# A change to a kernel

A Trainium2 kernel in raw Bass. Each change is traced through the code before it is run; then its result is given, and at the end why.

## The inputs

From the reference program:

~~~python
kernel_name = 'mk_decoder_preln_d2_seqx_r4_66af73'
~~~

The reference program's inputs, by name, type and shape:

~~~text
x: float32 [4, 512, 256]
ctx_1024: float32 [4, 512, 256]
L0_attn_W_attn: float32 [768, 256]
L0_attn_b_attn: float32 [768]
L0_attn_W_proj: float32 [256, 256]
L0_attn_b_proj: float32 [256]
L0_ffn_router_w: float32 [8, 256]
L0_ffn_experts_bias: float32 [8]
L0_ffn_w1: float32 [8, 256, 512]
L0_ffn_w3: float32 [8, 256, 512]
L0_ffn_w2: float32 [8, 512, 256]
L0_ffn_sw1: float32 [1, 256, 512]
L0_ffn_sw3: float32 [1, 256, 512]
L0_ffn_sw2: float32 [1, 512, 256]
L1_attn_W_qkv: float32 [768, 256]
L1_attn_b_qkv: float32 [768]
L1_attn_W_out: float32 [256, 256]
L1_attn_b_out: float32 [256]
L1_xattn_Wq: float32 [256, 256]
L1_xattn_bq: float32 [256]
L1_xattn_Wkv: float32 [256, 512]
L1_xattn_bkv: float32 [512]
L1_xattn_Wo: float32 [256, 256]
L1_xattn_bo: float32 [256]
L1_ffn_gate_w: float32 [8, 256]
L1_ffn_w1: float32 [8, 1024, 256]
L1_ffn_w2: float32 [8, 256, 1024]
L1_ffn_w3: float32 [8, 1024, 256]
~~~

## The kernel

This version passes the check below. Parts that the changes do not touch are left out, as marked.

~~~python
from contextlib import ExitStack
import numpy as np
import concourse.bass as bass
from concourse import mybir
F32 = mybir.dt.float32
F32R = mybir.dt.float32r
BF16 = mybir.dt.bfloat16
I32 = mybir.dt.int32
U32 = mybir.dt.uint32
ALU = mybir.AluOpType
ACT = mybir.ActivationFunctionType
AX = mybir.AxisListType
P = 128
B, T, D = 4, 512, 256
NT = T // P
CC = D // P
H, HD = 16, 16
# ... lines 18 to 23 left out
class Steps:
    def __init__(self, sem, per):
        self.sem, self.per = sem, per
    def begin(self, eng):
        eng.sem_inc(self.sem, self.per)
    def count(self, b, step):
        return (b + 1) * self.per + step + 1
    def wait(self, eng, b, step):
        eng.wait_ge(self.sem, self.count(b, step))
def wait_all(eng, *waits):
    values = [s.count(b, step) for s, b, step in waits]
    for v in values:
        eng.compute_val(v)
    for (s, _, _), v in zip(waits, values):
        eng.wait_ge(s.sem, v)
# ... lines 39 to 42 left out
def attention_slot(b, g, nxt, prev, kind):
    cross = kind == "cross"
    last = (b, g - 1) if g else (prev, NG - 1)
    maxima = (b, g + 2) if g < 2 else (nxt, g - 2)
    rows = (b, g + 1) if g < 3 else (nxt, 0)
# ... lines 48 to 53 left out
        if nxt is not None and j in rests:
# ... lines 55 to 85 left out
        if nxt is not None and j in preps:
# ... lines 87 to 121 left out
def run_attention(eng, kind, do):
    def steps(schedule):
        for kind, b, g, j in schedule:
            if kind in do:
                do[kind](b, g, j)
    steps(attention_prologue(kind))
    for b in range(B):
        for g in range(NG):
            steps(attention_slot(b, g, b + 1 if b + 1 < B else None, b - 1 if b else None, kind))
    steps(attention_tail(B - 1, kind))
def attention(nc, tag, x, const, w, kind):
    cross, causal = kind == "cross", kind == "causal"
    with ExitStack() as ctx:
        def sb(name, shape, dt=F32):
            return ctx.enter_context(nc.sbuf_tensor(f"{tag}_sb_{name}", shape, dt))
        def ps(name, shape, dt=F32):
            return ctx.enter_context(nc.psum_tensor(f"{tag}_{name}", shape, dt))
        def sem(name):
            sems.append(nc.alloc_semaphore(name=f"{tag}_{name}"))
            return sems[-1]
        def steps(name, per):
            return Steps(sem(name), per)
        sems = []
        ctx.callback(nc.all_engine_barrier)
        ctx.callback(nc.clear_and_free_semaphores, sems)
# ... lines 147 to 151 left out
        stats = sb("stats", [P, NT, 6])
        mv = sb("mv", [P, NT, 2])
        rstd = sb("rstd", [P, 2, NT])
        xn = sb("xn", [P, NT, D])
        xnT = sb("xnT", [P, CC, T])
# ... lines 157 to 174 left out
        nothing = sb("nothing", [P, 1])
# ... lines 176 to 186 left out
        ln_stats = steps("ln_stats", 2 * NT)
        ln_rstd = steps("ln_rstd", 2)
        xn_done = steps("xn_done", NT)
# ... lines 190 to 216 left out
        TURNS = 8 * NG * each
        turns = [n % 3 for n in range(TURNS)]
# ... lines 219 to 224 left out
        def scores_read(eng, b, turn):
            for n in range(turn - 1, turn - TURNS, -1):
# ... lines 227 to 229 left out
                if n % each == 0:
                    if not isinstance(of, int) or of >= 0:
                        exp_done.wait(eng, of, 8 * slot + j)
                        return
                else:
                    if slot >= 2:
                        of = of + 1
                    if not isinstance(of, int) or 0 <= of < B:
                        a_max.wait(eng, of, 8 * ((slot + 2) % NG) + j)
# ... lines 239 to 241 left out
        def stacks_wait(eng, b, i):
            if isinstance(b, int) and b == 0:
                return
            for g in (2 * (i % 2), 2 * (i % 2) + 1):
                eng.wait_ge((stacked if i < 2 else kstacked)[g], b * STACKED)
# ... lines 247 to 251 left out
        def in_part(part, chunk, p, e):
            at = 32 * (p % 4) + 16 * e
            return part[at:at + 16, chunk, :].bitcast(F32)
        def in_stack(st, p, e, n):
            at = 64 * e + 16 * n
# ... lines 257 to 259 left out
        def _(sp):
# ... lines 261 to 263 left out
            sp.dma_start(bv[:, :], w["bv"] if cross else w["bv"].to_broadcast([P, D])).then_inc(w_in, 16)
            sp.dma_start(bo[:, :], w["bo"].to_broadcast([P, D])).then_inc(w_in, 16)
            def context_in(b, *_):
# ... lines 267 to 269 left out
            def stack(b, g, _):
                hg = g // 2
                wait_all(sp, (hi_done, b, hg), (lo_done, b, hg), (s_ready, b - 1, 8 * g + 7))
                for p in (2 * g, 2 * g + 1):
                    for e in range(2):
                        for n, part in enumerate((hi, lo, hi)):
                            sp.dma_start(in_stack(qst, p, e, n), in_part(part, hg, p, e)).then_inc(stacked[g], 16)
            def rows(b, g, _):
                row_read.wait(sp, b, g)
# ... lines 279 to 285 stand in the diff
            k_free.begin(pool)
            x_biased.begin(pool)
            if not cross:
                vaug_done.begin(pool)
            def ln(b, *_):
                ln_stats.wait(pool, b, 2 * NT - 1)
                xn_done.wait(pool, b - 1, NT - 1)
                pool.tensor_tensor(rstd[:, 0, :], mv[:, :, 1], const["eps"][:, :], ALU.add).then_inc(ln_rstd.sem, 1)
                ln_rstd.wait(pool, b, 0)
                pool.tensor_tensor(rstd[:, 1, :], rstd[:, 0, :], const["minus_half"][:, :], ALU.pow
                                   ).then_inc(ln_rstd.sem, 1)
# ... lines 297 to 303 left out
            def stack(b, g, _):
# ... lines 305 to 314 left out
            def bias(b, *_):
                if b == 0:
                    pool.wait_ge(w_in, NW * 16)
                xn_done.wait(pool, b, NT - 1)
# ... lines 319 to 333 left out
        def _(dve):
# ... lines 335 to 337 left out
            def ln(b, *_):
                if causal and isinstance(b, int) and b == 1:
                    dve.wait_ge(const["x_in"], 16)
                ln_stats.wait(dve, b - 1, 2 * NT - 1)
                for t in range(NT):
                    dve.bn_stats(stats[:, t, :], x[:, bass.ds(b * NT + t, 1), :]).then_inc(ln_stats.sem, 1)
                ln_stats.wait(dve, b, NT - 1)
                ln_rstd.wait(dve, b - 1, 1)
                xn_done.wait(dve, b - 1, NT - 1)
                dve.memset(nothing[:, :], 0.0)
                for t in range(NT):
                    dve.bn_aggr(mv[:, t, :], stats[:, t, :]).then_inc(ln_stats.sem, 1)
            def normal(b, *_):
                ln_stats.wait(dve, b, 2 * NT - 1)
                ln_rstd.wait(dve, b, 1)
                m_ready.wait(dve, b - 1, 1)
                for t in range(NT):
                    dve.tensor_scalar(xn[:, t, :], x[:, bass.ds(b * NT + t, 1), :], mv[:, t, 0:1],
                                      rstd[:, 1, t:t + 1], ALU.subtract, ALU.mult).then_inc(xn_done.sem, 1)
# ... lines 357 to 389 left out
            def invert(b, g, _):
# ... lines 391 to 393 left out
                dve.reciprocal(rz[:, :, :], by_query[:, :, :, HD]).then_inc(z_read.sem, 1)
# ... lines 395 to 416 left out
            def scale_v(b, g, kt):
# ... lines 418 to 423 left out
                dve.reciprocal(rzsum[:, :, :], zsum[:, n % 4:n % 4 + 2, :]).then_inc(rz_done.sem, 1)
                rz_done.wait(dve, b, w)
                pv_done.wait(dve, b - 1, w)
                at = HD * (g % 2)
                dve.tensor_tensor(vaug[:, kt, GH * g:GH * g + GH, at:at + HD],
# ... lines 429 to 431 left out
                                  ALU.mult).then_inc(vaug_done.sem, 1)
# ... lines 433 to 439 left out
        def _(act):
            for s in (m_act, row_read, hi_done, exp_done, o_copied) + (() if cross else (oT_copied,)):
                s.begin(act)
            def prep(b, use, _):
                m_ready.wait(act, b, use) if not 2 <= use < 6 else None
                if use < 2:
                    act.activation(xnT[:, use, :], m_ps[:, :], ACT.Copy).then_inc(m_act.sem, 1)
# ... lines 447 to 493 left out
        def _(pe):
# ... lines 495 to 502 left out
            def prep(b, use, _):
                reader, step = reads_m(use)
                take_m(reader, b, step)
                if use < 2:
                    xn_done.wait(pe, b, NT - 1)
# ... lines 508 to 521 left out
                else:
                    src = ctxT if cross else xnT
                    for t in (2 * (use - 6), 2 * (use - 6) + 1):
                        at = m_ps[:, (t % 2) * D:(t % 2 + 1) * D]
# ... lines 526 to 531 left out
            def scores_by_query(b, g, j):
# ... lines 533 to 539 left out
                at = scores[turns[turn]]
                for e in range(2):
                    rows = slice(64 * e, 64 * e + 48)
# ... lines 543 to 547 left out
            def masked(at, mask):
                for half in range(2):
                    for e in range(2):
                        rows = slice(64 * e, 64 * e + 64)
# ... lines 552 to 560 left out
            def scores_by_key(b, g, j):
# ... lines 562 to 569 left out
                c0, at = first_col(kt), scores[turns[turn]]
                for e in range(2):
                    rows = slice(64 * e, 64 * e + (48 if cross else 49))
# ... lines 573 to 620 left out
def load_constants(nc, ctx, x, inputs):
    const = {}
    def sb(name, shape, dt=F32):
        const[name] = ctx.enter_context(nc.sbuf_tensor(f"const_{name}", shape, dt))
        return const[name]
    ident, rope, ones = sb("ident", [P, P]), sb("rope", [P, T]), sb("ones", [P, P])
    minus_half, eps = sb("minus_half", [P, NT]), sb("eps", [P, NT])
# ... lines 628 to 640 stand in the diff
        @block.sync
        def _(sp):
            xs = inputs["x"].rearrange("b (t p) d -> p (b t) d", p=P)
            sp.dma_start(x[:, 0:NT, :], xs[:, 0:NT, :]).then_inc(loaded, 16)
            sp.dma_start(ident[:, :], inputs["ident"]).then_inc(loaded, 16)
# ... lines 646 to 665 stand in the diff
        def sb(name, shape, dt=F32):
            return ctx.enter_context(nc.sbuf_tensor(f"{tag}_sb_{name}", shape, dt))
        def ps(name, shape, dt=F32):
            return ctx.enter_context(nc.psum_tensor(f"{tag}_{name}", shape, dt))
        def steps(name, per):
            return Steps(ctx.enter_context(nc.semaphore(f"{tag}_{name}")), per)
        FC = T // P
        stats = sb("stats", [P, NT, 6])
        mv = sb("mv", [P, NT, 2])
        rstd = sb("rstd", [P, 2, NT])
        xn = sb("xn", [P, NT, D])
        xnT = sb("xnT", [P, CC, T])
# ... lines 678 to 681 left out
        nothing = sb("nothing", [P, 1])
        t_ps = ps("t_ps", [P, CC, T])
        g_ps = ps("g_ps", [P, FC, T])
        y_ps = ps("y_ps", [P, 2, 2, D])
        ctxT_in = ctx.enter_context(nc.semaphore(f"{tag}_ctxT_in"))
        ctxN_in = ctx.enter_context(nc.semaphore(f"{tag}_ctxN_in"))
        ln_stats = steps("ln_stats", 2 * NT)
        ln_rstd = steps("ln_rstd", 2)
        xn_done = steps("xn_done", NT)
        t_ready = steps("t_ready", CC)
# ... lines 692 to 698 left out
        def run(eng, do):
# ... lines 700 to 704 left out
            def body(b, nxt):
                step("IN", b)
                step("G", b)
                if nxt is not None:
                    step("LN", nxt)
                step("Y", b, 0)
                if nxt is not None:
                    step("T", nxt)
                step("Y", b, 1)
            batch_body(eng, B, body)
        @block.sync
        def _(sp):
            def context_in(b):
                wait_all(sp, (g_ready, b - 1, FC - 1))
# ... lines 719 to 729 left out
        def _(dve):
            for s in (ln_stats, xn_done, t_read, h_done, x_added):
                s.begin(dve)
            def gate(b):
                for f in range(FC):
                    g_gelu.wait(dve, b, f)
                    y_ready.wait(dve, b - 1, 1)
                    dve.tensor_tensor(h[:, f, :], g_ps[:, f, :], gelu[:, f, :], ALU.mult).then_inc(h_done.sem, 1)
            def add(b, j):
                y_ready.wait(dve, b, j)
                xs = x[:, bass.ds(b * NT + 2 * j, 2), :]
                dve.tensor_tensor(xs, y_ps[:, j, :, :], xs, ALU.add).then_inc(x_added.sem, 1)
            def transposed(b):
                for c in range(CC):
                    t_ready.wait(dve, b, c)
                    g_ready.wait(dve, b - 1, FC - 1)
                    dve.tensor_copy(xnT[:, c, :], t_ps[:, c, :]).then_inc(t_read.sem, 1)
# ... lines 747 to 759 left out
        def _(pe):
            for s in (t_ready, g_ready, y_ready):
                s.begin(pe)
            def transpose(b):
                xn_done.wait(pe, b, NT - 1)
                for c in range(CC):
# ... lines 766 to 769 left out
                    ins.then_inc(t_ready.sem, 1)
            def hidden(b):
                pe.wait_ge(ctxT_in, (b + 1) * 16)
                t_read.wait(pe, b, CC - 1)
# ... lines 774 to 779 left out
            def output(b, j):
                if j == 0:
                    pe.wait_ge(ctxN_in, (b + 1) * 16)
                    h_done.wait(pe, b, FC - 1)
# ... lines 784 to 790 left out
def inverse_deviation(pool, b, mv, rstd, const, ln_stats, ln_rstd, xn_done):
    ln_stats.wait(pool, b, 2 * NT - 1)
    xn_done.wait(pool, b - 1, NT - 1)
    pool.tensor_tensor(rstd[:, 0, :], mv[:, :, 1], const["eps"][:, :], ALU.add).then_inc(ln_rstd.sem, 1)
    ln_rstd.wait(pool, b, 0)
    pool.tensor_tensor(rstd[:, 1, :], rstd[:, 0, :], const["minus_half"][:, :], ALU.pow).then_inc(ln_rstd.sem, 1)
def normalise(dve, b, x, stats, mv, rstd, xn, nothing, ln_stats, ln_rstd, xn_done, xn_read, last_read):
    ln_stats.wait(dve, b - 1, 2 * NT - 1)
    for t in range(NT):
        dve.bn_stats(stats[:, t, :], x[:, bass.ds(b * NT + t, 1), :]).then_inc(ln_stats.sem, 1)
    ln_stats.wait(dve, b, NT - 1)
    ln_rstd.wait(dve, b - 1, 1)
    xn_done.wait(dve, b - 1, NT - 1)
    dve.memset(nothing[:, :], 0.0)
    for t in range(NT):
        dve.bn_aggr(mv[:, t, :], stats[:, t, :]).then_inc(ln_stats.sem, 1)
    ln_stats.wait(dve, b, 2 * NT - 1)
    ln_rstd.wait(dve, b, 1)
    if xn_read is not None:
        xn_read.wait(dve, b - 1, last_read)
    for t in range(NT):
        dve.tensor_scalar(xn[:, t, :], x[:, bass.ds(b * NT + t, 1), :], mv[:, t, 0:1],
                          rstd[:, 1, t:t + 1], ALU.subtract, ALU.mult).then_inc(xn_done.sem, 1)
# ... lines 814 to 821 stand in the diff
        def sb(name, shape, dt=F32):
# ... lines 823 to 831 stand in the diff
        hi1, lo1, hi3, lo3 = (sb(n, [P, 2, CC, width], F32R) for n in ("hi1", "lo1", "hi3", "lo3"))
# ... lines 833 to 839 stand in the diff
                sp.dma_start(raw13[:, n, :, cols],
                             w[name][bass.ds(e, 1), :, cols].rearrange("o (c p) f -> p (o c) f", p=P)
                             ).then_inc(w13_in[f], 16)
        def load_w2(sp, k, e):
            sp.dma_start(raw2[:, k % n2, :, :], w["w2"][bass.ds(e, 1)].rearrange("o (c p) d -> p (o c) d", p=P)
                         ).then_inc(w2_in[k % n2], 16)
# ... lines 846 to 858 stand in the diff
        def ps(name, shape):
            return ctx.enter_context(nc.psum_tensor(f"{tag}_{name}", shape, F32))
        def sem(name):
            return ctx.enter_context(nc.semaphore(f"{tag}_{name}"))
        stats = sb("stats", [P, NT, 6])
        mv = sb("mv", [P, NT, 2])
        rstd = sb("rstd", [P, 2, NT])
        nothing = sb("nothing", [P, 1])
        router = sb("router", [P, CC, E])
        rbias = sb("rbias", [P, E])
        r = {n: sb(n, [P, NTILE, E]) for n in ("lg", "eq", "cand", "oh0", "oh1", "l2", "ab", "df", "keep",
# ... lines 870 to 875 stand in the diff
        expert_f = sb("expert_f", [P, NBLK])
        t_ps = ps("t_ps", [P, CC, T])
        l_ps = ps("l_ps", [P, NTILE, E])
        rank_ps = ps("rank_ps", [P, NTILE, E])
        count_ps = ps("count_ps", [P, E])
        ln_stats = Steps(sem("ln_stats"), 2 * NT)
        ln_rstd = Steps(sem("ln_rstd"), 2)
        xn_done = Steps(sem("xn_done"), NT)
        t_ready = Steps(sem("t_ready"), CC)
        t_read = Steps(sem("t_read"), CC)
        router_in = sem("router_in")
        logits_ready = sem("logits_ready")
        routed = sem("routed")
# ... lines 889 to 894 stand in the diff
            sp.dma_start(router[:, :, :], w["router"].rearrange("(c p) e -> p c e", p=P)).then_inc(router_in, 16)
            sp.dma_start(rbias[:, :], w["router_bias"].to_broadcast([P, E])).then_inc(router_in, 16)
            if shared:
# ... lines 898 to 911 stand in the diff
            for b in range(B):
                for c in range(CC):
                    t_ready.wait(act, b, c)
                    act.activation(xnT[:, c, b * T:(b + 1) * T], t_ps[:, c, :], ACT.Copy).then_inc(t_read.sem, 1)
            if phi:
                for k, name in enumerate(("df", "l2")):
                    act.wait_ge(routed, PHI_EXP[k])
                    act.activation(r[name][:, :, :], r[name][:, :, :], ACT.Exp).then_inc(route_exp, 1)
            else:
                act.wait_ge(routed, TOP2_EXP)
                act.activation(c1["ex"][:, :], c1["ex"][:, :], ACT.Exp).then_inc(route_exp, 1)
        @block.tensor
        def _(pe):
# ... lines 925 to 933 left out
            for b in range(B):
                xn_done.wait(pe, b, NT - 1)
                for c in range(CC):
# ... lines 937 to 940 left out
                    ins.then_inc(t_ready.sem, 1)
# ... lines 942 to 951 left out
            for tile in range(NTILE):
                ins = pe.matmul(count_ps[:, :], const["ones_b"][:, :], both[:, tile, :],
                                start=tile == 0, stop=tile == NTILE - 1)
            ins.then_inc(ranked, 1)
        @block.vector
        def _(dve):
# ... lines 958 to 964 stand in the diff
            step = [0]
            def then(ins):
                step[0] += 1
                ins.then_inc(routed, 1)
                dve.wait_ge(routed, step[0])
            top_two(dve, then, step, const, l_ps, rbias, both, r, c1, weight, phi, route_exp, chosen)
# ... lines 971 to 976 left out
def top_two(dve, then, step, const, l_ps, rbias, both, r, c1, weight, phi, route_exp, chosen):
    def full(t):
# ... lines 979 to 989 left out
    def unmasked_sum(m, ex, drop, out, nexp):
# ... lines 991 to 994 left out
        then(dve.scalar_tensor_tensor(full(keep), full(ab), 0.02, full(keep), ALU.mult, ALU.is_ge))
        if drop is not None:
            then(dve.scalar_tensor_tensor(full(keep), full(drop), 0.0, full(keep), ALU.is_equal, ALU.mult))
        then(dve.tensor_tensor(full(ex), full(lg), wide(c1[m]), ALU.subtract))
        then(dve.tensor_scalar(full(ex), full(ex), 0.0, None, ALU.min))
        assert step[0] == PHI_EXP[nexp - 1], step[0]
# ... lines 1001 to 1007 stand in the diff
    then(dve.scalar_tensor_tensor(full(l2), full(oh0), -3e38, full(lg), ALU.mult, ALU.add))
    top(l2, "m2", oh1)
    then(dve.tensor_tensor(full(both), full(oh0), full(oh1), ALU.add))
    dve.sem_inc(chosen, 1)
    if phi:
        unmasked_sum("m2", l2, oh0, weight[1], 2)
    else:
        then(dve.tensor_tensor(c1["ex"][:, :], c1["m2"][:, :], c1["m1"][:, :], ALU.subtract))
# ... lines 1016 to 1023 stand in the diff
    along = iota[:, 0:E].unsqueeze(1).to_broadcast([P, E, E])
    down = iota[:, 0:E].unsqueeze(2).to_broadcast([P, E, E])
    then(dve.tensor_copy(c8["count"][:, :], count_ps[:, :]))
    then(dve.scalar_tensor_tensor(fills[:, :, :], along, float(BLK),
                                  c8["count"][:, :].unsqueeze(2).to_broadcast([P, E, E]), ALU.mult, ALU.is_lt))
    then(dve.tensor_reduce(c8["used"][:, :], fills[:, :, :], AX.X, ALU.add))
# ... lines 1030 to 1038 left out
        then(dve.tensor_reduce(c1["at"][:, :], r["mine"][:, :, :], AX.X, ALU.add))
        then(dve.tensor_copy(place[k][:, :], c1["at"][:, :]))
# ... lines 1041 to 1045 left out
def run_blocks(eng, nblk, nf, do):
    def step(kind, i, k, f=0):
        if kind in do:
            do[kind](i, k, f)
    def chunks(i, k, f, ahead):
        step("G", i, k, f)
        h_first = nf > 2 and f == nf - 1
        if h_first:
            step("H", i, k, f)
        if ahead:
            step("W", i, k + 1, f)
        if nf == 2:
            step("V", i, k, f)
        if not h_first:
            step("H", i, k, f)
    def body(i, k, after):
        for f in range(2, nf):
            chunks(i, k, f, after >= 1)
        for t in range(BLK // P):
            if after:
                chunks(i, k + 1, t, after >= 2)
            if t == 0 and after >= 2:
                step("T", i, k + 2)
            step("Y", i, k, t)
        if after and nf > 2:
            for f in range(nf):
                step("V", i, k + 1, f)
    for kind in ("T", "C") if do.get("rows first") else ("C", "T"):
        step(kind, 0, 0)
    for f in range(2):
# ... lines 1076 to 1094 stand in the diff
        def ps(name, shape):
            return ctx.enter_context(nc.psum_tensor(f"{tag}_x{name}", shape, F32))
        def sem(name):
            return ctx.enter_context(nc.semaphore(f"{tag}_x{name}"))
        silu = sb("silu", [P, 2, 2 * BLK])
        h = sb("h", [P, 2, 2 * BLK])
        h_hi = sb("h_hi", [P, 2, FC, BLK], F32R)
        h_lo = sb("h_lo", [P, 2, FC, BLK], F32R)
# ... lines 1103 to 1123 stand in the diff
        rows_split = Steps(sem("rows_split"), 2)
        rows_done = Steps(sem("rows_done"), 2)
        w13_split = Steps(sem("w13_split"), 2 * NF)
        w13_done = Steps(sem("w13_done"), 2 * NF)
        w2_split = Steps(sem("w2_split"), 2 * NF)
        w2_done = Steps(sem("w2_done"), 2 * NF)
        g_ready = Steps(sem("g_ready"), 2 * NF)
        g_silu = Steps(sem("g_silu"), 2 * NF)
        h_made = Steps(sem("h_made"), 2 * NF)
        h_split = Steps(sem("h_split"), 2 * NF)
# ... lines 1134 to 1139 stand in the diff
        @block.sync
        def _(sp):
            if not routed:
                e = sp.value_load(first[0][0:1, 0:1], min_val=0, max_val=E - 1)
                for f in range(NF):
                    w13_done.wait(sp, 0, f)
# ... lines 1146 to 1157 stand in the diff
                sp.sem_inc(w2_free, 1)
                load_w2(sp, k + 2, e)
            def ahead(i, k, after):
                if after >= 2:
                    e = expert(i, k + 2)
                    if n2 == 2:
                        load_next_w2(i, k, e)
                    for f in range(2, NF):
                        wait_all(sp, (w13_done, i, (k + 1) * NF + f))
                        load_w13(sp, e, f)
                if after >= 3:
                    first = expert(i, k + 3)
# ... lines 1170 to 1183 stand in the diff
            if not routed[4]:
                for f in range(NF):
                    load_w13(sp, e, f)
                load_w2(sp, 0, e)
            if n2 == 2:
                load_w2(sp, 1, then)
# ... lines 1190 to 1241 stand in the diff
            if n2 == 1 or not routed:
                return loads(i, k)
            return 1 + i + k // 2 + (1 if routed[4] and k % 2 == 0 else 0)
        @block.scalar
        def _(act):
            for s in (rows_split, w13_split, w2_split, g_silu, h_split):
                s.begin(act)
            def rows_of(i, k, _):
                if routed:
                    t_ready.wait(act, i, k)
# ... lines 1252 to 1286 left out
        def _(dve):
# ... lines 1288 to 1317 left out
            def rest_h(i, k, f):
# ... lines 1319 to 1321 left out
                at = (slice(None), k % 2, slice(2 * f, 2 * f + 2), slice(None))
                dve.tensor_tensor(h_lo[at].rearrange("p c n -> p (c n)"), h[:, f % 2, :],
                                  h_hi[at].bitcast(F32).rearrange("p c n -> p (c n)"), ALU.subtract
                                  ).then_inc(h_done.sem, 1)
            def output(i, k, t):
                if t < BLK // P - 1:
# ... lines 1328 to 1351 stand in the diff
                s.begin(pe)
            def transpose(i, k, _):
                pe.wait_ge(rows_in[k % 2], (i + k // 2 + 1) * 16)
                rows_done.wait(pe, i, k - 2)
                for c in range(CC):
                    for t in range(BLK // P):
                        ins = pe.transpose(t_ps[:, k % 2, c, t * P:(t + 1) * P],
                                           rows[:, k % 2, t, c * P:(c + 1) * P], const["ident"][:, :])
                ins.then_inc(t_ready.sem, 1)
# ... lines 1361 to 1382 left out
            def output(i, k, t):
                buf2 = k % n2 if routed else 0
                if t == 0:
# ... lines 1386 to 1390 left out
                    y_read.wait(pe, i, k - 2)
# ... lines 1392 to 1401 left out
        const = load_constants(nc, ctx, x, inputs)
# ... lines 1403 to 1416 left out
def layout(i):
    a = {"x": i["x"], "ctx": i["ctx_1024"], "ctxT": i["ctx_1024"].transpose(0, 2, 1)}
    at = np.arange(P)
    a["ident"] = np.eye(P, dtype=np.float32)
    a["rope"] = np.tile(rope_factor().T, (P // HD, 1))
    whole = np.stack([a["ident"], np.where(at[None] > at[:, None], NEG, 0),
# ... lines 1423 to 1428 stand in the diff
        if cross:
            rows = rows.transpose(0, 2, 1, 3, 4)
        return rows.reshape(NG // 2, P, D).transpose(1, 0, 2)
    def attn(tag, wt, bias, wout, bout):
        a[tag + "_wqkv"] = wt
        a[tag + "_bqk"] = bias[0:2 * D].reshape(2 * CC, P).T
# ... lines 1435 to 1461 left out
~~~

## The check

Each version is built for the chip and then run in the instruction-level simulator with its race detector on. The run must end, and the outputs must be finite and agree with the reference within bounds. A version can fail by a data race, a semaphore race, a deadlock, NaN or inf, wrong values, a read of memory that it has not written, or a refusal by the build. The simulator fills memory that was never written with NaN and refuses most reads of bytes that still belong to an earlier tile. The race detector takes semaphore waits and drains, with what follows from them, as order. Queue order serves between TensorE's matmuls and transposes, except in the row-tile case below; on another engine it does not order a compute instruction's write after an earlier compute instruction's read, whatever the distance. It also counts as data races, when nothing orders them, two engines on one PSUM bank and 32-partition quadrant, reads included; two matmuls from different row tiles of one tiling mode into one bank and quadrant; and two Pool instructions in which different Q7 cores both read or both write the same 16 partitions, the cores being counted from each operand's start partition. A wait on an engine's compute instruction covers its earlier compute instructions. Most reads of SBUF or PSUM bytes last written under another tensor's name are refused, padding included.

## Change 1, to the kernel above

~~~diff
--- before.py
+++ after.py
@@ -279,7 +279,11 @@
                 for i in range(GH):
                     sp.dma_start(qst[64 * (i % 2) + 48:64 * (i % 2) + 49, 2 * g + i // 2, :].bitcast(F32),
                                  mT[i:i + 1, g, :].bitcast(F32)).then_inc(row_in[g], 16)
-            run_attention(sp, kind, {"STACK": stack} | ({"LN1": context_in} if cross else {"M": rows}))
+            def blanks(b, *_):
+                if b:
+                    blank_rows(sp, const, 1, slice((b - 1) * NBLK // (B - 1), b * NBLK // (B - 1)))
+            run_attention(sp, kind, {"STACK": stack} | ({"LN1": context_in} if cross else {"M": rows})
+                          | ({"LN1": blanks} if kind == "full" else {}))
         @block.gpsimd
         def _(pool):
             ln_rstd.begin(pool)
@@ -628,13 +632,15 @@
     halves = sb("halves", [P, 3, 2, P])
     iota = sb("iota", [P, 32])
     before = sb("before", [P, P])
-    zeros = sb("zeros", [P, D])
-    for name in ("rows", "outs"):
-        const[name + "_dram"] = nc.dram_tensor(name + "_dram", (NBLK * BLK, D), F32, kind="Internal").ap()
+    blank = sb("blank", [P, BLK // P, REC])
+    token = sb("token", [P, NTILE + BLK // P])
+    for n in range(2):
+        const[f"rows{n}"] = nc.dram_tensor(f"rows{n}_dram", (NBLK * BLK, REC), F32, kind="Internal").ap()
+        const[f"sum{n}"] = nc.dram_tensor(f"sum{n}_dram", (B * T + BLK, D), F32, kind="Internal").ap()
     ident_b, mask_q, mask_k = (sb(n, [P, 2, P], BF16) for n in ("ident_b", "mask_q", "mask_k"))
     before_b, ones_b = (sb(n, [P, P], BF16) for n in ("before_b", "ones_b"))
     const["x_in"] = ctx.enter_context(nc.semaphore("x_in"))
-    const["rows_zeroed"] = ctx.enter_context(nc.semaphore("rows_zeroed"))
+    const["rows_blank"] = [ctx.enter_context(nc.semaphore(f"rows_blank{n}")) for n in range(2)]
     loaded = ctx.enter_context(nc.semaphore("const_loaded"))
     made = ctx.enter_context(nc.semaphore("const_made"))
     with nc.Block() as block:
@@ -646,20 +652,23 @@
             sp.dma_start(rope[:, :], inputs["rope"]).then_inc(loaded, 16)
             sp.dma_start(halves[:, :, :, :], inputs["halves"]).then_inc(loaded, 16)
             sp.dma_start(iota[:, :], inputs["iota"]).then_inc(loaded, 16)
+            sp.dma_start(token[:, :], inputs["token"]).then_inc(loaded, 16)
             sp.dma_start(before[:, :], inputs["before"]).then_inc(loaded, 16)
             sp.dma_start(x[:, NT:, :], xs[:, NT:, :]).then_inc(const["x_in"], 16)
         @block.vector
         def _(dve):
-            dve.memset(zeros[:, :], 0.0).then_inc(made, 1)
+            dve.memset(blank[:, :, :], 0.0).then_inc(made, 1)
             dve.memset(ones[:, :], 1.0).then_inc(made, 1)
             dve.memset(minus_half[:, :], -0.5).then_inc(made, 1)
             dve.memset(eps[:, :], EPS).then_inc(made, 1)
-            dve.wait_ge(loaded, 6 * 16)
+            dve.wait_ge(loaded, 7 * 16)
+            dve.wait_ge(made, 1)
+            dve.tensor_copy(blank[:, :, ID], token[:, NTILE:]).then_inc(made, 1)
             for n, half in enumerate((ident_b, mask_q, mask_k)):
                 dve.tensor_copy(half[:, :, :], halves[:, n, :, :]).then_inc(made, 1)
             dve.tensor_copy(before_b[:, :], before[:, :]).then_inc(made, 1)
             dve.memset(ones_b[:, :], 1.0).then_inc(made, 1)
-            dve.wait_ge(made, 9)
+            dve.wait_ge(made, 10)
     return const
 def geglu(nc, tag, x, const, w):
     with ExitStack() as ctx:
@@ -814,8 +823,14 @@
 E, TOP = 8, 2
 BLK = 256
 NTILE = B * NT
-GATHER = 4
 NBLK = (B * T * TOP - E) // BLK + E
+ID, WT, REC = D, D + 1, D + 2
+def blank_rows(nc_queue, const, layer, part=slice(0, NBLK)):
+    rows = const[f"rows{layer}"].rearrange("(n t p) d -> p n t d", p=P, t=BLK // P)
+    for t in range(BLK // P):
+        nc_queue.dma_start(rows[:, part, t, :],
+                           const["blank"][:, t, :].unsqueeze(1).to_broadcast([P, part.stop - part.start, REC])
+                           ).then_inc(const["rows_blank"][layer], 16)
 def moe(nc, tag, x, const, w, width, phi, shared, out=None):
     FC = width // P
     with ExitStack() as ctx:
@@ -823,9 +838,9 @@
             return ctx.enter_context(nc.sbuf_tensor(f"{tag}_sb_{name}", shape, dt))
         def sem(name):
             return ctx.enter_context(nc.semaphore(f"{tag}_{name}"))
-        xn = sb("xn", [P, B, NT, D])
-        weight = [sb(f"weight{k}", [P, NTILE]) for k in range(TOP)]
+        xn = sb("xn", [P, B, NT, REC])
         place = [sb(f"place{k}", [P, NTILE], U32) for k in range(TOP)]
+        weight1 = sb("weight1", [P, NTILE])
         block_expert = sb("block_expert", [P, NBLK], I32)
         n2 = 2 if FC == 4 else 1
         raw13, raw2 = sb("raw13", [P, 2, CC, width]), sb("raw2", [P, n2, FC, D])
@@ -833,7 +848,7 @@
         hi2, lo2 = (sb(n, [P, n2, FC, D], F32R) for n in ("hi2", "lo2"))
         w13_in = [sem(f"w13_in{f}") for f in range(FC // 2)]
         w2_in = [sem(f"w2_in{k}") for k in range(n2)]
-        scattered = sem("scattered")
+        scattered = [sem(f"scattered{k}") for k in range(2)]
         def load_w13(sp, e, f):
             cols = slice(2 * f * P, (2 * f + 2) * P)
             for n, name in enumerate(("w1", "w3")):
@@ -846,13 +861,13 @@
         buffers = (raw13, raw2, (hi1, lo1), (hi3, lo3), (hi2, lo2), w13_in, w2_in)
         with ExitStack() as early:
             xnT = early.enter_context(nc.sbuf_tensor(f"{tag}_sb_xnT", [P, CC, B * T], F32))
-            routing(nc, tag, x, const, w, phi, shared, xn, xnT, weight, place, block_expert, load_w13, load_w2)
+            routing(nc, tag, x, const, w, phi, shared, xn, xnT, weight1, place, block_expert, load_w13, load_w2)
             if shared:
-                experts(nc, tag + "s", x, const, FC, xnT, buffers, scatter=(xn, place, scattered),
+                experts(nc, tag + "s", x, const, FC, xnT, buffers, scatter=(xn, weight1, place, scattered),
                         first=(block_expert, load_w13, load_w2))
-        experts(nc, tag, x, const, FC, None, buffers, scatter=(xn, place, scattered),
-                routed=(weight, block_expert, load_w13, load_w2, shared), out=out)
-def routing(nc, tag, x, const, w, phi, shared, xn, xnT, weight, place, block_expert, load_w13, load_w2):
+        experts(nc, tag, x, const, FC, None, buffers, scatter=(xn, weight1, place, scattered),
+                routed=(None, block_expert, load_w13, load_w2, shared), out=out)
+def routing(nc, tag, x, const, w, phi, shared, xn, xnT, weight1, place, block_expert, load_w13, load_w2):
     with ExitStack() as ctx:
         def sb(name, shape, dt=F32):
             return ctx.enter_context(nc.sbuf_tensor(f"{tag}_sb_{name}", shape, dt))
@@ -870,6 +885,7 @@
                                                "row", "mine")}
         both = sb("both", [P, NTILE, E], BF16)
         c1 = {n: sb(n, [P, NTILE]) for n in ("m1", "m2", "first", "ex", "den", "at")}
+        weight = [xn[:, :, :, WT].rearrange("p b t -> p (b t)"), weight1[:, :]]
         c8 = {n: sb(n, [P, E]) for n in ("count", "used", "start", "end")}
         c88 = {n: sb(n, [P, E, E]) for n in ("fills", "before")}
         ends = sb("ends", [P, NBLK, E])
@@ -889,6 +905,8 @@
         route_exp = sem("route_exp")
         chosen = sem("chosen")
         ranked = sem("ranked")
+        noted = sem("noted")
+        summed = sem("summed")
         block = ctx.enter_context(nc.Block())
         @block.sync
         def _(sp):
@@ -898,14 +916,19 @@
                 for f in range(w["w1"].shape[2] // P // 2):
                     load_w13(sp, E, f)
                 load_w2(sp, 0, E)
-                sp.dma_start(const["rows_dram"].rearrange("(n p) d -> p n d", p=P),
-                             const["zeros"][:, :].unsqueeze(1).to_broadcast([P, NBLK * BLK // P, D])
-                             ).then_inc(const["rows_zeroed"], 16)
+                blank_rows(sp, const, 0)
+            else:
+                sp.dma_start(const["sum1"][0:B * T].rearrange("(n p) d -> p n d", p=P), x[:, :, :]).then_inc(summed, 16)
         @block.gpsimd
         def _(pool):
             ln_rstd.begin(pool)
             for b in range(B):
                 inverse_deviation(pool, b, mv, rstd, const, ln_stats, ln_rstd, xn_done)
+            pool.tensor_copy(xn[:, :, :, ID].rearrange("p b t -> p (b t)"), const["token"][:, 0:NTILE]
+                             ).then_inc(noted, 1)
+            if not shared:
+                pool.wait_ge(summed, 16)
+            pool.wait_ge(noted, 1)
         @block.scalar
         def _(act):
             t_read.begin(act)
@@ -958,7 +981,7 @@
             for s in (ln_stats, xn_done):
                 s.begin(dve)
             for b in range(B):
-                normalise(dve, b, x, stats, mv, rstd, xn[:, b, :, :], nothing, ln_stats, ln_rstd, xn_done,
+                normalise(dve, b, x, stats, mv, rstd, xn[:, b, :, 0:D], nothing, ln_stats, ln_rstd, xn_done,
                           None, None)
             dve.wait_ge(logits_ready, B)
             dve.wait_ge(router_in, 32)
@@ -1001,7 +1024,7 @@
         dve.wait_ge(route_exp, nexp)
         then(dve.tensor_tensor(full(ex), full(ex), full(keep), ALU.mult))
         then(dve.tensor_reduce(c1["den"][:, :], full(ex), AX.X, ALU.add))
-        then(dve.reciprocal(out[:, :], c1["den"][:, :]))
+        then(dve.reciprocal(out, c1["den"][:, :]))
     top(lg, "m1", oh0)
     if phi:
         unmasked_sum("m1", r["df"], None, weight[0], 1)
@@ -1016,8 +1039,8 @@
         assert step[0] == TOP2_EXP
         dve.wait_ge(route_exp, 1)
         then(dve.tensor_scalar(c1["den"][:, :], c1["ex"][:, :], 1.0, None, ALU.add))
-        then(dve.reciprocal(weight[0][:, :], c1["den"][:, :]))
-        then(dve.tensor_tensor(weight[1][:, :], c1["ex"][:, :], weight[0][:, :], ALU.mult))
+        then(dve.reciprocal(weight[0], c1["den"][:, :]))
+        then(dve.tensor_tensor(weight[1], c1["ex"][:, :], weight[0], ALU.mult))
 def placement(dve, then, const, rank_ps, count_ps, r, c1, c8, c88, ends, expert_f, place, block_expert):
     iota = const["iota"]
     fills, before = c88["fills"], c88["before"]
@@ -1076,19 +1099,16 @@
         chunks(0, 0, f, True)
         if f == 0:
             step("T", 0, 1)
-    turns = (nblk - 2) // 2
-    with eng.Fori(0, turns) as i:
-        body(i, 0, 2)
-        body(i, 1, 2)
-    for n in range(2 * turns, nblk):
-        body(turns, n - 2 * turns, min(2, nblk - 1 - n))
+    for n in range(nblk):
+        body(n // 2, n % 2, min(2, nblk - 1 - n))
 def experts(nc, tag, x, const, FC, xnT, buffers, scatter, routed=None, out=None, first=None):
     NF = FC // 2
     nblk = NBLK if routed else B * T // BLK
     raw13, raw2, (hi1, lo1), (hi3, lo3), (hi2, lo2), w13_in, w2_in = buffers
     n2 = 2 if NF == 2 else 1
-    xn, place, scattered = scatter
+    xn, weight1, place, scattered = scatter
     scatter_here = not routed or not routed[4]
+    blanks = BLK // P * (1 if not routed else B - 1)
     with ExitStack() as ctx:
         def sb(name, shape, dt=F32):
             return ctx.enter_context(nc.sbuf_tensor(f"{tag}_sb_x{name}", shape, dt))
@@ -1103,21 +1123,17 @@
         rows_hi = sb("rows_hi", [P, 2, CC, BLK], F32R)
         rows_lo = sb("rows_lo", [P, 2, CC, BLK], F32R)
         if routed:
-            rows = sb("rows", [P, 2, BLK // P, D])
+            rows = sb("rows", [P, 2, BLK // P, REC])
             y = sb("y", [P, 2, BLK // P, D])
-            back = [xn[:, :, :, :].rearrange("p b t d -> p (b t) d")]
-            if 2 * CC * FC * P >= NTILE * D:
-                back.append(raw13[:, :, :, :].rearrange("p n c f -> p (n c f)").rearrange("p (t d) -> p t d", d=D))
-            else:
-                back.append(sb("back", [P, NTILE, D])[:, :, :])
+            note = sb("note", [P, 4, BLK // P, REC - D])
             t_ps = ps("t_ps", [P, 2, CC, BLK])
         g_ps = ps("g_ps", [P, 2, 2, 2 * BLK])
         y_ps = ps("y_ps", [P, 2, BLK // P, D])
         if routed:
             rows_in = [sem(f"rows_in{k}") for k in range(2)]
             stored = [sem(f"stored{k}") for k in range(2)]
-            gathered = [sem(f"gathered{n}") for n in range(NTILE // GATHER)]
-            added = sem("added")
+            x_in = sem("x_in")
+            noted = Steps(sem("noted"), 2)
             w2_free = sem("w2_free")
             out_stored = sem("out_stored")
             t_ready = Steps(sem("t_ready"), 2)
@@ -1134,6 +1150,10 @@
         h_done = Steps(sem("h_done"), 2 * NF)
         y_ready = Steps(sem("y_ready"), 2)
         y_read = Steps(sem("y_read"), 2)
+        summed = sem("summed")
+        reweighed = sem("reweighed")
+        layer = 1 if out is not None else 0
+        rows_dram, total = const[f"rows{layer}"], const[f"sum{layer}"]
         block = ctx.enter_context(nc.Block())
         def two_chunks(t, k, f):
             return t[:, k, :, 2 * f * P:(2 * f + 2) * P]
@@ -1146,12 +1166,17 @@
                     first[1](sp, e, f)
                 w2_done.wait(sp, 0, NF - 1)
                 first[2](sp, 0, e)
+                for n in range(nblk):
+                    y_read.wait(sp, n // 2, n % 2)
+                    sp.dma_start(total[n * BLK:(n + 1) * BLK].rearrange("(t p) d -> p t d", p=P), x[:, 2 * n:2 * n + 2, :]
+                                 ).then_inc(summed, 16)
+                sp.wait_ge(summed, nblk * 16)
                 return
             _, block_expert, load_w13, load_w2, _ = routed
             def expert(i, k):
                 return sp.value_load(block_expert[0:1, bass.ds(i * 2 + k, 1)], min_val=0, max_val=E - 1)
             def load_rows(i, k):
-                sp.dma_start(rows[:, k % 2, :, :], const["rows_dram"][bass.ds((i * 2 + k) * BLK, BLK), :].rearrange(
+                sp.dma_start(rows[:, k % 2, :, :], rows_dram[bass.ds((i * 2 + k) * BLK, BLK), :].rearrange(
                     "(t p) d -> p t d", p=P)).then_inc(rows_in[k % 2], 16)
             def load_next_w2(i, k, e):
                 wait_all(sp, (w2_done, i, (k + 2 - n2) * NF + NF - 1))
@@ -1170,14 +1195,11 @@
                     wait_all(sp, (w13_done, i, (k + 2) * NF))
                     load_w13(sp, first, 0)
                 if after >= 4:
-                    wait_all(sp, (t_ready, i, k + 2))
+                    wait_all(sp, (t_ready, i, k + 2), (noted, i, k + 2))
                     load_rows(i, k + 4)
                 if after >= 3:
                     wait_all(sp, (w13_done, i, (k + 2) * NF + 1))
                     load_w13(sp, first, 1)
-                wait_all(sp, (y_read, i, k))
-                sp.dma_start(const["outs_dram"][bass.ds((i * 2 + k) * BLK, BLK), :].rearrange("(t p) d -> p t d", p=P),
-                             y[:, k % 2, :, :]).then_inc(stored[k % 2], 16)
                 if after >= 2 and n2 == 1:
                     load_next_w2(i, k, e)
             e, then = expert(0, 0), expert(0, 1)
@@ -1190,52 +1212,73 @@
             for f in range(NF):
                 w13_done.wait(sp, 0, f)
                 load_w13(sp, then, f)
-            for k in range(2):
-                sp.sem_inc(stored[k], 16)
-            sp.wait_ge(scattered, TOP * NTILE * 16)
+            for half in range(2):
+                sp.wait_ge(scattered[half], TOP * NTILE // 2 * 16)
             load_rows(0, 0)
             load_rows(0, 1)
             t_ready.wait(sp, 0, 0)
+            noted.wait(sp, 0, 0)
             load_rows(0, 2)
             e = expert(0, 2)
             w13_done.wait(sp, 0, NF)
             load_w13(sp, e, 0)
             t_ready.wait(sp, 0, 1)
+            noted.wait(sp, 0, 1)
             load_rows(0, 3)
             w13_done.wait(sp, 0, NF + 1)
             load_w13(sp, e, 1)
             if n2 == 1:
                 w2_done.wait(sp, 0, NF - 1)
                 load_w2(sp, 1, then)
-            loops = (nblk - 4) // 2
-            with sp.Fori(0, loops) as i:
-                ahead(i, 0, 4)
-                ahead(i, 1, 4)
-            for n in range(2 * loops, nblk):
-                ahead(loops, n - 2 * loops, min(4, nblk - 1 - n))
-            if out is not None:
+            for n in range(nblk):
+                ahead(n // 2, n % 2, min(4, nblk - 1 - n))
+            for k in range(2):
+                sp.wait_ge(stored[k], (nblk + 1 - k) // 2 * 32)
+            if out is None:
                 for b in range(B):
-                    sp.wait_ge(added, (b + 1) * NT * TOP)
-                    sp.dma_start(out[b].rearrange("(t p) d -> p t d", p=P), x[:, b * NT:(b + 1) * NT, :]
-                                 ).then_inc(out_stored, 16)
-                sp.wait_ge(out_stored, B * 16)
+                    sp.dma_start(x[:, b * NT:(b + 1) * NT, :],
+                                 total[b * T:(b + 1) * T].rearrange("(t p) d -> p t d", p=P)).then_inc(x_in, 16)
+                sp.wait_ge(x_in, B * 16)
+            else:
+                sp.dma_start(out.rearrange("b t d -> (b t) d"), total[0:B * T]).then_inc(out_stored, 16)
+                sp.wait_ge(out_stored, 16)
         @block.gpsimd
         def _(pool):
             if scatter_here:
-                pool.wait_ge(const["rows_zeroed"], 16)
-                for tile in range(NTILE):
-                    for k in range(TOP):
-                        pool.indirect_dma_start(const["rows_dram"], bass.IndirectOffsetOnAxis(
-                            ap=place[k][:, tile:tile + 1], axis=0), xn[:, tile // NT, tile % NT, :], None
-                            ).then_inc(scattered, 16)
-            if routed:
-                for k in range(2):
-                    pool.wait_ge(stored[k], ((nblk + 1 - k) // 2 + 1) * 16)
-                for tile in range(NTILE):
-                    for k in range(TOP):
-                        pool.indirect_dma_start(back[k][:, tile, :], None, const["outs_dram"],
-                                                bass.IndirectOffsetOnAxis(ap=place[k][:, tile:tile + 1], axis=0)
-                                                ).then_inc(gathered[tile // GATHER], 16)
+                pool.wait_ge(const["rows_blank"][layer], blanks * 16)
+                for k in range(TOP):
+                    for half in range(2):
+                        tiles = range(half * NTILE // 2, (half + 1) * NTILE // 2)
+                        if k:
+                            pool.wait_ge(scattered[half], NTILE // 2 * 16)
+                            pool.tensor_copy(xn[:, half * B // 2:(half + 1) * B // 2, :, WT].rearrange("p b t -> p (b t)"),
+                                             weight1[:, tiles.start:tiles.stop]).then_inc(reweighed, 1)
+                            pool.wait_ge(reweighed, half + 1)
+                        for tile in tiles:
+                            pool.indirect_dma_start(rows_dram, bass.IndirectOffsetOnAxis(
+                                ap=place[k][:, tile:tile + 1], axis=0), xn[:, tile // NT, tile % NT, :], None
+                                ).then_inc(scattered[half], 16)
+            if not routed:
+                return
+            noted.begin(pool)
+            def notes(i, k, _):
+                pool.wait_ge(rows_in[k % 2], (i + k // 2 + 1) * 16)
+                if 2 * i + k >= 4:
+                    y_read.wait(pool, i, k - 4)
+                pool.tensor_copy(note[:, (2 * i + k) % 4, :, :], rows[:, k % 2, :, D:REC]).then_inc(noted.sem, 1)
+            def add_up(i, k, t):
+                if t < BLK // P - 1:
+                    return
+                noted.wait(pool, i, k)
+                y_read.wait(pool, i, k)
+                n = 2 * i + k
+                if n:
+                    pool.wait_ge(stored[(n - 1) % 2], ((n - 1) // 2 + 1) * 32)
+                for t in range(BLK // P):
+                    pool.indirect_dma_start(total, bass.IndirectOffsetOnAxis(
+                        ap=note[:, (2 * i + k) % 4, t, 0:1].bitcast(U32), axis=0), y[:, k % 2, t, :], None,
+                        compute_op=ALU.add).then_inc(stored[k % 2], 16)
+            run_blocks(pool, nblk, NF, {"T": notes, "Y": add_up})
         def loads(i, k):
             return 1 + (i * 2 + k + (1 if routed[4] else 0) if routed else 0)
         def w2_loads(i, k):
@@ -1328,24 +1371,17 @@
                     return
                 y_ready.wait(dve, i, k)
                 if routed:
-                    dve.wait_ge(stored[k % 2], (i + k // 2 + 1) * 16)
-                    ins = dve.tensor_copy(y[:, k % 2, :, :], y_ps[:, k % 2, :, :])
+                    if 2 * i + k >= 2:
+                        dve.wait_ge(stored[k % 2], (2 * i + k) // 2 * 32)
+                    noted.wait(dve, i, k)
+                    ins = dve.tensor_tensor(y[:, k % 2, :, :], y_ps[:, k % 2, :, :],
+                                            note[:, (2 * i + k) % 4, :, WT - D].unsqueeze(2).to_broadcast([P, BLK // P, D]), ALU.mult)
                 else:
                     xs = x[:, bass.ds(i * 4 + 2 * k, 2), :]
                     ins = dve.tensor_tensor(xs, y_ps[:, k % 2, :, :], xs, ALU.add)
                 ins.then_inc(y_read.sem, 1)
             run_blocks(dve, nblk, NF, {"C": prepare, "G": hidden, "H": rest_h, "T": rows_of, "Y": output}
                        | ({"W": rest_w13, "V": rest_w2} if routed else {"rows first": True}))
-            if routed:
-                for tile in range(NTILE):
-                    for k in range(TOP):
-                        if k == 0 and tile % GATHER == 0:
-                            dve.wait_ge(gathered[tile // GATHER], GATHER * TOP * 16)
-                        if k:
-                            dve.wait_ge(added, tile * TOP + 1)
-                        dve.scalar_tensor_tensor(x[:, tile, :], back[k][:, tile, :],
-                                                 routed[0][k][:, tile:tile + 1], x[:, tile, :], ALU.mult, ALU.add
-                                                 ).then_inc(added, 1)
         @block.tensor
         def _(pe):
             for s in (g_ready, y_ready) + ((t_ready,) if routed else ()):
@@ -1423,6 +1459,8 @@
                       np.where(at[None] < at[:, None], NEG, 0)]).astype(np.float32)
     a["halves"] = np.tile(whole.reshape(3, 2, P // 2, P).transpose(2, 0, 1, 3), (2, 1, 1, 1))
     a["iota"] = np.tile(np.arange(32, dtype=np.float32), (P, 1))
+    a["token"] = np.ascontiguousarray((at[:, None] + P * np.arange(NTILE + BLK // P)[None]).astype(np.int32)
+                                      ).view(np.float32)
     a["before"] = (at[:, None] < at[None]).astype(np.float32)
     def by_two_groups(wt, cross):
         rows = wt.reshape(NG // 2, 2, GH, HD, D)
~~~

### Trace

Step 1. The hunks in order:
- Attention SP: `blanks` on `LN1` for kind "full" writes `rows1`.
- Constants: `zeros` becomes `blank` [P,2,258] and `token` [P,18]. New DRAM `rows0/1` (5888 rows of 258) and `sum0/1` (2304 rows of 256). `loaded` waits 7*16, `made` waits 10.
- `blank_rows` is added and `GATHER` goes.
- `moe`: `xn` widens to 258 columns, `weight[0]` becomes its column 257, `weight1` stands alone, `scattered` becomes a pair.
- Routing: SP blanks `rows0` or copies x to `sum1`. Pool writes the ID column. New semaphores `noted` and `summed`.
- `run_blocks` and the SP loop are unrolled.
- `experts`: the `back`, `gathered` and `added` path goes. In come `note` (4 slots), `stored` at 32 per block, accumulating scatters into `total`, and a read-back or output DMA.
- DVE `output` multiplies by the noted weight. `layout` adds `token`.

Step 2. Constants. SP loads x, ident, rope, halves, iota, token and before: seven DMAs, matching `7 * 16`. For `made`: four memsets, the new copy, three halves, `before_b`, `ones_b`, ten in all. The copy into `blank[:, :, ID]` overwrites memset bytes after `dve.wait_ge(made, 1)`. The first increment is the blank memset's, and all four come from one in-order engine. Its source `token[:, NTILE:]` is [P,2], loaded by then. Column 257 stays 0.

Step 3. Blanks. NBLK = (4096-8)//256+8 = 23. For b=1,2,3 the parts are 0:7, 7:15 and 15:23, two DMAs each, six in all; `blanks = 2*(B-1)` = 6. Layer 0 gets two DMAs from routing and the shared pass waits for 2*16. Destination [P,n,258] matches the broadcast source. How often "full" attention and `LN1` run, and which layer is shared, is in left-out lines.

Step 4. Is every column of `xn` written before the first scatter? DVE `normalise` writes 0:D. Pool writes ID for all 16 tiles and waits `noted` 1. DVE writes WT through `weight[0]`, whose b stride is four t strides, so "p (b t)" merges. The scatters come in a later block, and the place writes they use were already read this way.

Step 5. Scatter, k=0: half 0 issues tiles 0-7 and half 1 issues 8-15, so each semaphore reaches 128. For k=1, half 0 waits 128, every increment issued on it, then copies `weight1[:, 0:8]` into batches 0:2 and waits `reweighed` 1. Half 1 does batches 2:4 and waits 2. No in-flight DMA reads the overwritten column. SP waits 16*16 = 256 on each. Closed by the full-count waits.

Step 6. Who fills `total`? Layer 0: block n of the shared pass waits `y_read` for n and stores x[:, 2n:2n+2] to rows 256n onward, eight stores over 2048 rows, with `summed` 128 awaited. Layer 1: one copy of x, and Pool waits `summed` 16 before the block ends. Rows 2048-2303 have no printed writer.

Step 7. Are those rows touched? 5888-4096 = 1792 row places keep blank IDs p+128*(16+t), 2048 to 2303. `compute_op=ALU.add` on them must read the destination; the Trainium skill's DMA page says the accumulate reads its destination and writes it later. So 0*y is added to unwritten bytes, NaN in the simulator. The NaN stays in those rows: the read-back uses `total[b * T:(b + 1) * T]` up to 2048, and the output uses `total[0:B * T]`. No compute engine reads them. Whether the simulator objects to an accumulate onto unwritten DRAM is not shown. This is the main open risk.

Step 8. Are indices unique within one DMA? A block belongs to one expert, so its tokens differ. Blanks take distinct (t,p) IDs, so t=0 and t=1 are disjoint too. The same token in another block is ordered: add_up(n) waits `stored[(n-1)%2]` at ((n-1)//2+1)*32. n=1 waits 32 on slot 0; n=2 waits 32 on slot 1; n=22 waits 11*32 on slot 1 (blocks 1 to 21). Each is the full count issued so far, so the lost-update warning for accumulates is met.

Step 9. `y` reuse. DVE output(n) waits `stored[n%2]` at (n//2)*32: n=2 waits 32, n=22 waits 352, all prior even blocks. Block n's own increments follow `y_read` n. Add_up waits `y_read` n before its DMAs.

Step 10. `note` reuse. notes(n) runs in body n-2. DVE's read is closed by `y_read` of n-4. The DMA's offset read of block n-4 is closed because add_up(n-3), in body n-3, already waited for `stored` of n-4. notes(4) in body 2 follows add_up(1), which waited for stored 0. The write is followed by `noted` waits in both readers. Operands: PSUM [P,2,256] times SBUF [P,2,1] broadcast on DVE is one PSUM input, legal. Pool touches SBUF only.

Step 11. `rows` reuse. load_rows(n+2) waits `t_ready` n and `noted` n in the prologue and in `ahead` (k+2 then k+4). notes(n) waits `rows_in[n%2]` at (n//2+1)*16, the count PE waits.

Step 12. Deadlock? Pool notes(2) needs load 2, which needs PE T(0) and notes(0), both early. DVE output(2) needs add_up(0), which follows notes(2). Middle trip: output(n) needs add_up(n-2), after notes(n), after load n in ahead(n-4), which waits w13_done of block n-2, produced before body n-2. No edge returns to output(n). Last: nothing loads beyond 22, since after>=4 ends at n=18. Final waits are 12*32 and 11*32, for twelve even and eleven odd blocks.

Step 13. Removed waits: the primed `stored`, the outs store and SP's `y_read` wait guarded only removed buffers. `load_next_w2` keeps its `w2_done` wait. DVE no longer touches x in the routed pass, so SP's x loads meet no reader before the block ends. Unrolled `body(n//2, n%2)` gives the same 2i+k as before. About forty `value_load` calls per layer are unrolled; register use is not shown.

Step 14. IDs are int32 bits in fp32, tiny subnormals. They pass through fp32-to-fp32 copies and DMAs, and an unchanged value converts to the same bits. The Trainium skill states no flush for these copies. `bitcast(U32)` gives the offset.

Step 15. Space: `back` disappears where allocated, and the added columns are 8 bytes per tile.

Step 16. Weighing: counts, reuse and ordering close. The riskiest new access is the accumulating scatter into `total`, ordered by `pool.wait_ge(stored[(n - 1) % 2], ((n - 1) // 2 + 1) * 32)`. Its unwritten padding rows never reach an output, but a strict check on NaN or unwritten reads could trip there, and the unrolled register loads are a lesser doubt. A pass is forecast with moderate confidence.

Verdict before the run: it passes the check (chance of passing: 62 in 100).

### Result

The version passed the check. It also gave the right result on a Trainium2 chip.

## Why change 1 passed

A near version failed with a data race:

~~~text
RaceCondition: Single-core race (core 0)
READ(l0m_sb_xnote) without proper synchronization with prior op WRITE(l0m_sb_xnote) which is Pool instruction #298, but this READ is only synchronized with Pool instructions through #297.
Prior Instruction I-6669 :  PL TensorCopy wait:S[l0m_xy_read]>=R[Pool_tmp_6666] out=[dt.float32@l0m_sb_xnote_set:[[8, 128], [1, 4]]] in=[dt.float32@l0m_sb_xrows_set+256:[[1032, 128], [258, 2], [1, 2]]]  update:S[l0m_xnoted]++1
[cut]
~~~

From that version to this one (the hunks that bear on the fault; one other is left out):

~~~diff
--- before.py
+++ after.py
@@ -1100,10 +1100,6 @@
         if f == 0:
             step("T", 0, 1)
-    turns = (nblk - 2) // 2
-    with eng.Fori(0, turns) as i:
-        body(i, 0, 2)
-        body(i, 1, 2)
-    for n in range(2 * turns, nblk):
-        body(turns, n - 2 * turns, min(2, nblk - 1 - n))
+    for n in range(nblk):
+        body(n // 2, n % 2, min(2, nblk - 1 - n))
 def experts(nc, tag, x, const, FC, xnT, buffers, scatter, routed=None, out=None, first=None):
     NF = FC // 2
@@ -1130,5 +1126,5 @@
             rows = sb("rows", [P, 2, BLK // P, REC])
             y = sb("y", [P, 2, BLK // P, D])
-            note = sb("note", [P, 2, BLK // P, REC - D])
+            note = sb("note", [P, 4, BLK // P, REC - D])
             t_ps = ps("t_ps", [P, 2, CC, BLK])
         g_ps = ps("g_ps", [P, 2, 2, 2 * BLK])
@@ -1270,18 +1262,20 @@
                 return
             noted.begin(pool)
-            for k in range(2):
-                pool.sem_inc(stored[k], 32)
             def notes(i, k, _):
                 pool.wait_ge(rows_in[k % 2], (i + k // 2 + 1) * 16)
-                y_read.wait(pool, i, k - 2)
-                pool.tensor_copy(note[:, k % 2, :, :], rows[:, k % 2, :, D:REC]).then_inc(noted.sem, 1)
+                if 2 * i + k >= 4:
+                    y_read.wait(pool, i, k - 4)
+                pool.tensor_copy(note[:, (2 * i + k) % 4, :, :], rows[:, k % 2, :, D:REC]).then_inc(noted.sem, 1)
             def add_up(i, k, t):
                 if t < BLK // P - 1:
                     return
+                noted.wait(pool, i, k)
                 y_read.wait(pool, i, k)
-                pool.wait_ge(stored[(k + 1) % 2], (i + (k + 1) // 2) * 32 + (0 if k % 2 else 32))
+                n = 2 * i + k
+                if n:
+                    pool.wait_ge(stored[(n - 1) % 2], ((n - 1) // 2 + 1) * 32)
                 for t in range(BLK // P):
                     pool.indirect_dma_start(total, bass.IndirectOffsetOnAxis(
-                        ap=note[:, k % 2, t, 0:1].bitcast(U32), axis=0), y[:, k % 2, t, :], None,
+                        ap=note[:, (2 * i + k) % 4, t, 0:1].bitcast(U32), axis=0), y[:, k % 2, t, :], None,
                         compute_op=ALU.add).then_inc(stored[k % 2], 16)
             run_blocks(pool, nblk, NF, {"T": notes, "Y": add_up})
@@ -1378,8 +1372,9 @@
                 y_ready.wait(dve, i, k)
                 if routed:
-                    dve.wait_ge(stored[k % 2], (i + k // 2 + 1) * 32)
+                    if 2 * i + k >= 2:
+                        dve.wait_ge(stored[k % 2], (2 * i + k) // 2 * 32)
                     noted.wait(dve, i, k)
                     ins = dve.tensor_tensor(y[:, k % 2, :, :], y_ps[:, k % 2, :, :],
-                                            note[:, k % 2, :, WT - D].unsqueeze(2).to_broadcast([P, BLK // P, D]), ALU.mult)
+                                            note[:, (2 * i + k) % 4, :, WT - D].unsqueeze(2).to_broadcast([P, BLK // P, D]), ALU.mult)
                 else:
                     xs = x[:, bass.ds(i * 4 + 2 * k, 2), :]
~~~

The place most easily broken is the reuse of `note` slots. `body` runs `step("T", i, k + 2)` before the last `step("Y", i, k, t)`, so Pool's notes(n+2) is issued before add_up(n), which uses `note` as its scatter offsets.

The near version had `note = sb("note", [P, 2, ...])` and index `k % 2`. There notes(n+2) overwrote block n's slot after waiting only for `y_read` of n, and add_up(n) then read that slot. The message fits: the prior write is a Pool TensorCopy into `xnote`, waiting on `xy_read`. The reader is not named, but DVE's read of block n comes before `y_read` of n, which notes(n+2) awaits. That leaves the scatter's offset read, covered only through Pool #297, one short of write #298. Even ordered, it would take block n+2's tokens (not run).

Now `(2 * i + k) % 4` puts n and n+2 in different slots. Slot reuse comes at notes(n+4), in body n+2. By then Pool has passed add_up(n+1), which waited `stored` of n in full, and DVE's read is covered by `y_read.wait(pool, i, k - 4)`. Unrolling makes the modulo-4 index a build-time number.

The deciding rule is in the code: a slot may be rewritten only after its last reader completes. The DMA skill page supports taking the full completion count as that proof.

The trace in hindsight. The forecast was right. Step 10 decided it: it follows `note` over four slots and finds that add_up(n-3) has awaited `stored` of n-4 before notes(n). Step 12 says that add_up(0) follows notes(2), but no step draws from that order that two slots would fail.

Step 13 is false where it says that the primed `stored` "guarded only removed buffers". The old DVE wait on `stored` guarded `y`, which remains; step 9 gives its new wait.

Step 7's doubt is settled for this run: accumulating onto unwritten rows 2048 to 2303 did not fail the check, and the chip's result was right. Step 13's register doubt is settled by the build. Steps 3 and 13 lean on left-out lines.

To carry over. When a note about a block is prefetched two blocks ahead on the same queue that later uses it, list the issue order of the prefetch and the last use, and count the slots so that a rewrite follows the awaited completion of every reader, an indirect DMA's offset read included.
